# A change to a kernel

A Trainium2 kernel in raw Bass. Each change is traced through the code before it is run; then its result is given, and at the end why.

## The inputs

From the reference program:

~~~python
kernel_name = 'mk_vit_tower_d1_tok_img768_r4_a41bc5'
~~~

The reference program's inputs, by name, type and shape:

~~~text
x: float32 [16, 3, 96, 96]
L0_tok_conv_w: float32 [192, 3, 16, 16]
L0_tok_conv_b: float32 [192]
L0_tok_pos_table: float32 [1024, 192]
L0_attn_w_in: float32 [576, 192]
L0_attn_w_out: float32 [192, 192]
L0_ffn_Wg: float32 [128, 192]
L0_ffn_e_bias: float32 [128]
L0_ffn_W_gate_up: float32 [128, 192, 928]
L0_ffn_W_down: float32 [128, 464, 192]
L0_ffn_Wsg: float32 [192, 928]
L0_ffn_Wsu: float32 [192, 928]
L0_ffn_Wsd: float32 [928, 192]
~~~

## The kernel

This version passes the check below. Parts that the changes do not touch are left out, as marked.

~~~python
from contextlib import ExitStack
import numpy as np
import concourse.bass as bass
from concourse import mybir
F32 = mybir.dt.float32
BF16 = mybir.dt.bfloat16
I32 = mybir.dt.int32
U32 = mybir.dt.uint32
ALU = mybir.AluOpType
ACT = mybir.ActivationFunctionType
AX = mybir.AxisListType
RMAX = bass.bass_isa.ReduceOp.max
IMAGES, CHANNELS, SIDE, PATCH = 16, 3, 96, 16
GRID = SIDE // PATCH
SEQ = GRID * GRID
TOKENS = IMAGES * SEQ
PIXELS = CHANNELS * PATCH * PATCH
PIX_CHUNKS = PIXELS // 128
D = 192
HALF = D // 2
TABLE_SIDE = 32
TT = 96
NT = TOKENS // TT
HEADS, HD = 12, 16
HEADS_HALF = HEADS // 2
PAIRS = IMAGES // 2
SLOT = 64
ROW = HEADS * SEQ
REP = 3
GROUPS = HEADS // REP
E, TOPK, CAP, INNER = 128, 6, 192, 464
WIDE = 2 * INNER
DOWN_FULL = 3
DOWN_REST = INNER - DOWN_FULL * 128
KEPT_MAX = TOKENS * TOPK
XROWS = KEPT_MAX + TT
XCOLS = D + 2
ITEMS_MAX = E + KEPT_MAX // (TT + 1)
TABLE = ITEMS_MAX + 5
RING = 4
NOWHERE = 65536.0
ROUTE_SCALE = 2.5
MAGIC = 12582912.0
QMAX = 127.0
TINY = 1e-8
EPS = 1e-5
C_IDENT = 0
C_BEFORE = 128
C_ONES = 256
C_POS = 384
C_COUNT = C_POS + TOKENS
C_HEADK = C_COUNT + TABLE
C_HEADV = C_HEADK + HEADS_HALF * SEQ
C_INDEX = C_HEADV + D
C_END = C_INDEX + 2
def constants():
    c = np.zeros((128, C_END), np.float32)
    c[:, C_IDENT:C_IDENT + 128] = np.eye(128)
    c[:, C_BEFORE:C_BEFORE + 128] = np.triu(np.ones((128, 128)), 1)
    c[:, C_ONES:C_ONES + 128] = 1
    for t in range(TOKENS):
        c[t % SEQ, C_POS + t] = 1
    c[SEQ, C_POS:C_POS + TOKENS] = 1
    c[:, C_COUNT:C_COUNT + TABLE] = np.arange(TABLE)
    for p in range(HALF):
        h = p // HD
        c[p, C_HEADK + h * SEQ:C_HEADK + (h + 1) * SEQ] = 1
    for p in range(REP * SEQ):
        for h in range(HEADS):
            if h % REP == p // SEQ:
                c[p, C_HEADV + h * HD:C_HEADV + (h + 1) * HD] = 1
    c[:, C_INDEX] = np.arange(128)
    c[:, C_INDEX + 1] = np.arange(128) + TOKENS
    return c
def table_steps():
    edges = np.arange(1.0 / TABLE_SIDE, 1.0, 1.0 / TABLE_SIDE, dtype=np.float32)
    at = np.arange(0.0, 1.0 - 1e-6, 1.0 / GRID, dtype=np.float32)
    return [int(v) for v in np.searchsorted(edges, at, side="right")]
def vit_tower(nc, patches, conv_w, conv_b, pos_table, w_in, w_out, w_gate, e_bias,
              w_gate_up, w_down, ws_gate, ws_up, ws_down, consts, out):
    steps = table_steps()
    x_rows = nc.dram_tensor("x_rows", [XROWS, XCOLS], F32).ap()
    sums = nc.dram_tensor("sums", [TOKENS + TT, D], F32).ap()
    with ExitStack() as ctx:
        def sem(name):
            return ctx.enter_context(nc.semaphore(name))
        def keep(name, shape, dt=F32):
            return ctx.enter_context(nc.sbuf_tensor(name, shape, dt))
        cst = keep("cst", [128, C_END])
        ident = cst[:, C_IDENT:C_IDENT + 128]
        before = cst[:, C_BEFORE:C_BEFORE + 128]
# ... lines 92 to 104 left out
        zrow = keep("zrow", [TT, XCOLS])
# ... lines 106 to 109 left out
        ps = ctx.enter_context(nc.psum_tensor("ps", [128, 8, 512], F32))
        def bank_b(i, n):
            return ps[:, i, 0:n // 2].bitcast(BF16)
        with ExitStack() as part:
            def attn(name, shape, dt=F32):
                return part.enter_context(nc.sbuf_tensor(name, shape, dt))
# ... lines 116 to 146 left out
        def moe(name, shape, dt=F32):
            return ctx.enter_context(nc.sbuf_tensor(name, shape, dt))
# ... lines 149 to 165 left out
        ecol = moe("ecol", [128, 16])
# ... lines 167 to 170 left out
        tab = moe("tab", [1, 6, TABLE], I32)
        limit = moe("limit", [TT, TABLE + 1])
        r_gu = moe("r_gu", [HALF, RING, 2 * WIDE])
        r_d = moe("r_d", [128, RING, (DOWN_FULL + 1) * D])
        xt = moe("xt", [TT, XCOLS])
        xT = moe("xT", [HALF, 2, TT])
        silu_g = moe("silu_g", [TT, INNER])
        inner = moe("inner", [TT, INNER])
        innerT = moe("innerT", [128, DOWN_FULL + 1, TT])
        cur = moe("cur", [TT, 2])
        prev = moe("prev", [TT, 1])
        go = moe("go", [TT, 3])
        goal = moe("goal", [TT, 1], I32)
        yrow = moe("yrow", [TT, D])
        sh_g = moe("sh_g", [TT, INNER])
        sh_u = moe("sh_u", [TT, INNER])
        sh_i = moe("sh_i", [TT, INNER])
        sh_iT = moe("sh_iT", [128, DOWN_FULL + 1, TT])
        sh_y = moe("sh_y", [TT, NT, D])
        (WI_S, WI_I, WO_S, WO_I, Z_S, Z_I, Q_S, K_S, V_S, Q_I, K_I, V_I, S_U, S_S, S_I,
         A_S, A_I, C_U, C_S, C_I, Y_U, Y_S, Y_I, R_S, R_I, T0) = range(26)
        def col(i, p=128):
            return sc[0:p, i:i + 1]
        ld_conv, ld_pix, ld_const, ld_pos = sem("ld_conv"), [sem(f"ld_pix{i}") for i in range(2)], sem("ld_const"), sem("ld_pos")
# ... lines 195 to 222 left out
        sh_T_done, sh_T_ready, sh_y_done, sh_y_ready = sem("sh_T_done"), sem("sh_T_ready"), sem("sh_y_done"), sem("sh_y_ready")
        sums_ready, sums_stored = sem("sums_ready"), sem("sums_stored")
        gu_loaded, d_loaded, rest_loaded, weights_ready = sem("gu_loaded"), sem("d_loaded"), sem("rest_loaded"), sem("weights_ready")
        x_loaded, xT_done, xT_ready = sem("x_loaded"), sem("xT_done"), sem("xT_ready")
        g_done, u_done, silu_ready, inner_ready = sem("g_done"), sem("u_done"), sem("silu_ready"), sem("inner_ready")
        iT_done, iT_ready, yy_done, y_ready, y_added = sem("iT_done"), sem("iT_ready"), sem("yy_done"), sem("y_ready"), sem("y_added")
        noted, goal_step, y_taken = sem("noted"), sem("goal_step"), sem("y_taken")
        dve_chain = sem("dve_chain")
        stored = sem("stored")
        block = ctx.enter_context(nc.Block())
        @block.sync
        def _(sp):
            sp.dma_start(cw[:], conv_w).then_inc(ld_conv, 16)
            for i in range(2):
                half = slice(i * TOKENS // 2, (i + 1) * TOKENS // 2)
                sp.dma_start(xp[:, :, half], patches[:, :, half]).then_inc(ld_pix[i], 16)
            sp.dma_start(wi[:], w_in).then_inc(ld_wi, 16)
            sp.dma_start(wo[:], w_out).then_inc(ld_wo, 16)
            for i in range(2):
                part = slice(i * INNER, (i + 1) * INNER)
                sp.dma_start(sh_gu[:, i, :, 0:INNER], ws_gate[:, part].rearrange("(c p) n -> p c n", p=HALF)).then_inc(ld_shared, 16)
                sp.dma_start(sh_gu[:, i, :, INNER:WIDE], ws_up[:, part].rearrange("(c p) n -> p c n", p=HALF)).then_inc(ld_shared, 16)
                full = ws_down[i * INNER:i * INNER + DOWN_FULL * 128, :]
                sp.dma_start(sh_d[:, i, 0:DOWN_FULL, :], full.rearrange("(c p) n -> p c n", p=128)).then_inc(ld_shared, 16)
                sp.dma_start(sh_d[0:DOWN_REST, i, DOWN_FULL, :], ws_down[i * INNER + DOWN_FULL * 128:(i + 1) * INNER, :]).then_inc(ld_shared, 16)
            sp.wait_ge(tables_ready, 1)
            sp.wait_ge(rows_zeroed, 16)
            n_used = sp.value_load(tab[0:1, 4, 1:2], min_val=1, max_val=E)
            with sp.Fori(0, n_used) as i:
                expert = sp.value_load(tab[0:1, 2, bass.ds(i, 1)], min_val=0, max_val=E - 1)
                free_at = sp.value_load(tab[0:1, 3, bass.ds(i, 1)], min_val=1, max_val=ITEMS_MAX + 2)
                sp.wait_ge(yy_done, free_at)
                sp.nop()
                slot = i % RING
                sp.dma_start(r_gu[:, bass.ds(slot, 1), :].rearrange("p a (c n) -> p (a c) n", c=2),
                             w_gate_up[bass.ds(expert, 1)].rearrange("a (c p) n -> p (a c) n", p=HALF)).then_inc(gu_loaded, 16)
                sp.dma_start(r_d[:, bass.ds(slot, 1), 0:DOWN_FULL * D].rearrange("p a (c n) -> p (a c) n", n=D),
                             w_down[bass.ds(expert, 1), 0:DOWN_FULL * 128, :].rearrange("a (c p) n -> p (a c) n", p=128)).then_inc(d_loaded, 16)
                sp.dma_start(r_d[0:DOWN_REST, bass.ds(slot, 1), DOWN_FULL * D:(DOWN_FULL + 1) * D].rearrange("p a n -> p (a n)"),
                             w_down[bass.ds(expert, 1), DOWN_FULL * 128:INNER, :].rearrange("a p n -> p (a n)")).then_inc(rest_loaded, 16)
                sp.wait_ge(d_loaded, 16 * i + 16)
                sp.wait_ge(rest_loaded, 16 * i + 16)
                sp.wait_ge(gu_loaded, 16 * i + 16)
                sp.sem_inc(weights_ready, 1)
            n_items = sp.value_load(tab[0:1, 4, 0:1], min_val=1, max_val=ITEMS_MAX)
            sp.wait_ge(y_added, 16 * n_items + 32)
            sp.dma_start(out, sums[0:TOKENS, :]).then_inc(stored, 16)
            sp.wait_ge(stored, 16)
        @block.gpsimd
        def _(pool):
            pool.memset(am[:], 0.0).then_inc(zeroed, 1)
            pool.memset(magic[:], MAGIC).then_inc(zeroed, 1)
            pool.memset(q_q[:], 0.0).then_inc(zeroed, 1)
            pool.memset(aT[:], 0.0).then_inc(zeroed, 1)
            pool.memset(zrow[:], 0.0).then_inc(zeroed, 1)
            n = [0]
            def all_max(first, width=1):
                n[0] += 1
                pool.wait_ge(amax, n[0])
                pool.partition_all_reduce(gm[:, first:first + width], am[:, first:first + width], 128, RMAX).then_inc(gmax, 1)
            all_max(0)
            all_max(1)
            all_max(2)
            for kc in range(2):
                pool.wait_ge(zT_ready, 2 * kc + 2)
                pool.tensor_copy(z_rep[:, kc, :, :].rearrange("p b (a k) -> p b a k", a=REP),
                                 zT[:, kc, :].rearrange("p (b k) -> p b k", b=IMAGES).unsqueeze(2).to_broadcast([HALF, IMAGES, REP, SEQ])).then_inc(zrep_ready, 1)
            all_max(3, 3)
            all_max(6)
            all_max(7)
            all_max(8)
            all_max(9)
            all_max(10)
            pool.wait_ge(zeroed, 5)
            pool.dma_start(x_rows.rearrange("(a p) c -> p a c", p=TT),
                           zrow[:, :].unsqueeze(1).to_broadcast([TT, XROWS // TT, XCOLS])).then_inc(rows_zeroed, 16)
            pool.dma_start(sums[TOKENS:TOKENS + TT, :], zrow[:, 0:D]).then_inc(y_added, 16)
            def shared_product(n):
                pool.wait_ge(sh_silu, n + 1)
                pool.wait_ge(sh_u_ready, n + 1)
                if n >= 1:
                    pool.wait_ge(sh_T_done, n)
                pool.tensor_tensor(sh_i[:], sh_g[:], sh_u[:], ALU.mult).then_inc(sh_in_ready, 1)
            pool.wait_ge(z2_ready, 1)
            for k in range(TOPK):
                shared_product(k)
                pool.tensor_copy(pairs[:, :, k, 0:D], z2[:, :, :]).then_inc(zcopy_ready, 1)
            pool.wait_ge(rows_zeroed, 16)
            pool.wait_ge(zcopy_ready, TOPK)
            for i in range(NT):
                pool.wait_ge(pairs_ready, i + 1)
                for k in range(TOPK):
                    pool.indirect_dma_start(x_rows[:, :], bass.IndirectOffsetOnAxis(dest_i[:, i, k:k + 1], 0),
                                            pairs[:, i, k, :], None, bounds_check=XROWS - 1, oob_is_err=False).then_inc(scattered, 16)
                shared_product(TOPK + i)
            pool.wait_ge(tables_ready, 1)
            pool.wait_ge(sums_stored, 16)
            n_items = pool.value_load(tab[0:1, 4, 0:1], min_val=1, max_val=ITEMS_MAX)
            end = pool.snap(n_items + 1)
            last_row = pool.to_reg(TOKENS + TT - 1)
            with pool.Fori(0, end) as i:
                pool.wait_ge(y_added, 16 * i + 16)
                pool.wait_ge(y_ready, i + 2)
                pool.sem_inc(y_taken, 1)
                pool.indirect_dma_start(sums[:, :], bass.IndirectOffsetOnAxis(goal[:, 0:1], 0), yrow[:, :], None,
                                        bounds_check=last_row, compute_op=ALU.add).then_inc(y_added, 16)
        @block.scalar
        def _(act):
            act.dma_start(cst[:], consts).then_inc(ld_const, 16)
            for i in range(GRID):
                for a in range(2):
# ... lines 334 to 345 left out
            for i in range(3):
                act.wait_ge(conv_done, i + 1)
                act.activation(h[:, 2 * i:2 * i + 2, :], ps[0:TT, i, 0:2 * D].rearrange("p (a c) -> p a c", a=2), ACT.Copy).then_inc(h_ready, 1)
            act.wait_ge(var_ready, 1)
            act.activation(nrm[:, 1, :], nrm[:, 0, :], ACT.Sqrt).then_inc(std_ready, 1)
# ... lines 351 to 403 left out
            for g in range(4):
                kc, half = g // 2, g % 2
                act.wait_ge(z2T_done, g + 1)
                act.activation(z2T[:, kc, half * 288:(half + 1) * 288], ps[0:HALF, g, 0:288], ACT.Copy).then_inc(z2T_ready, 1)
            for i in range(2):
                n = 4 if i == 0 else 2
                act.wait_ge(logits_done, i + 1)
                act.activation(sig[:, 4 * i:4 * i + n, :], ps[0:TT, 4 + i, 0:n * E].rearrange("p (a c) -> p a c", a=n), ACT.Sigmoid).then_inc(sig_ready, 1)
            for t in range(NT):
                for half in range(2):
                    n = 2 * t + half
                    act.wait_ge(sh_gu_done, 2 * n + 1)
                    if n >= 1:
                        act.wait_ge(sh_in_ready, n)
                    act.activation(sh_g[:], ps[0:TT, 0, 0:INNER], ACT.Silu).then_inc(sh_silu, 1)
                    act.wait_ge(sh_gu_done, 2 * n + 2)
                    act.activation(sh_u[:], ps[0:TT, 1, 0:INNER], ACT.Copy).then_inc(sh_u_ready, 1)
                    act.wait_ge(sh_T_done, n + 1)
                    if n >= 1:
                        act.wait_ge(sh_y_done, n)
                    act.activation(sh_iT[:, 0:DOWN_FULL, :], ps[:, 2, 0:DOWN_FULL * TT].rearrange("p (a c) -> p a c", c=TT), ACT.Copy).then_inc(sh_T_ready, 1)
                    act.activation(sh_iT[0:DOWN_REST, DOWN_FULL, :], ps[0:DOWN_REST, 2, DOWN_FULL * TT:(DOWN_FULL + 1) * TT], ACT.Copy).then_inc(sh_T_ready, 1)
                act.wait_ge(sh_y_done, 2 * t + 2)
                act.activation(sh_y[:, t, :], ps[0:TT, 3, 0:D], ACT.Copy).then_inc(sh_y_ready, 1)
            act.wait_ge(sums_ready, 1)
            act.dma_start(sums[0:TOKENS, :].rearrange("(t p) d -> p t d", p=TT), sh_y[:, :, :]).then_inc(sums_stored, 16)
            act.wait_ge(tables_ready, 1)
            act.wait_ge(scattered, 16 * NT * TOPK)
            n_items = act.value_load(tab[0:1, 4, 0:1], min_val=1, max_val=ITEMS_MAX)
            first_row = act.value_load(tab[0:1, 1, 0:1], min_val=0, max_val=KEPT_MAX)
            act.dma_start(xt[:, :], x_rows[bass.ds(first_row, TT), :]).then_inc(x_loaded, 16)
            act.wait_ge(xT_done, 1)
            act.activation(xT[:, :, :], ps[0:HALF, 4, 0:2 * TT].rearrange("p (a c) -> p a c", a=2), ACT.Copy).then_inc(xT_ready, 1)
            act.sem_inc(silu_ready, 1)
            act.wait_ge(noted, 1)
            with act.Fori(0, n_items + 1) as i:
                next_row = act.value_load(tab[0:1, 1, bass.ds(i + 1, 1)], min_val=0, max_val=KEPT_MAX)
                act.dma_start(xt[:, :], x_rows[bass.ds(next_row, TT), :]).then_inc(x_loaded, 16)
                act.wait_ge(g_done, i + 1)
                act.wait_ge(inner_ready, i + 1)
                act.activation(silu_g[:], ps[0:TT, 0, 0:INNER], ACT.Silu).then_inc(silu_ready, 1)
                act.wait_ge(xT_done, i + 2)
                act.activation(xT[:, :, :], ps[0:HALF, 4, 0:2 * TT].rearrange("p (a c) -> p a c", a=2), ACT.Copy).then_inc(xT_ready, 1)
                act.wait_ge(noted, i + 2)
                act.nop()
        @block.tensor
        def _(pe):
            pe.wait_ge(ld_conv, 16)
            pe.wait_ge(ld_const, 16)
            pe.wait_ge(ld_pos, 16 * (2 * GRID + 1))
            for t in range(NT):
# ... lines 455 to 460 left out
                if t % 2:
                    mm.then_inc(conv_done, 1)
            def turned(src, first_bank, ready, done):
                pe.wait_ge(ready, 1)
                for g in range(4):
                    kc, half = g // 2, g % 2
                    for j in range(3):
                        mm = pe.transpose(ps[0:HALF, first_bank + g, j * TT:(j + 1) * TT],
                                          src[:, 3 * half + j, kc * HALF:(kc + 1) * HALF], ident[0:TT, 0:TT])
                    mm.then_inc(done, 1)
# ... lines 471 to 606 left out
            pe.matmul(ps[0:TT, 7, 0:TABLE], lim_col[:, 0, :], oh[:, 0, :], start=True, stop=False)
            pe.matmul(ps[0:TT, 7, 0:TABLE], lim_col[:, 1, :], oh[:, 1, :], start=False, stop=True).then_inc(table_done, 1)
            for n in range(8, 12):
                shared(n)
            pe.wait_ge(tables_ready, 1)
            pe.wait_ge(sh_T_ready, 24)
            pe.wait_ge(sh_y_ready, NT)
            n_items = pe.value_load(tab[0:1, 4, 0:1], min_val=1, max_val=ITEMS_MAX)
            pe.wait_ge(x_loaded, 16)
            def turn_x():
                for kc in range(2):
                    mm = pe.transpose(ps[0:HALF, 4, kc * TT:(kc + 1) * TT], xt[:, kc * HALF:(kc + 1) * HALF], ident[0:TT, 0:TT])
                mm.then_inc(xT_done, 1)
            turn_x()
            pe.sem_inc(yy_done, 1)
            with pe.Fori(0, n_items + 1) as i:
                order = pe.value_load(tab[0:1, 0, bass.ds(i, 1)], min_val=0, max_val=E - 1)
                slot = order % RING
                gu = r_gu[:, bass.ds(slot, 1), :].rearrange("p a n -> p (a n)")
                pe.wait_ge(weights_ready, order + 1)
                pe.wait_ge(xT_ready, i + 1)
                pe.wait_ge(silu_ready, i + 1)
                for kc in range(2):
                    mm = pe.matmul(ps[0:TT, 0, 0:INNER], xT[:, kc, :], gu[:, kc * WIDE:kc * WIDE + INNER], start=(kc == 0), stop=(kc == 1))
                mm.then_inc(g_done, 1)
                pe.wait_ge(inner_ready, i + 1)
                for j in range(DOWN_FULL):
                    pe.transpose(ps[:, 2, j * TT:(j + 1) * TT], inner[:, j * 128:(j + 1) * 128], ident[0:TT, 0:TT])
                pe.transpose(ps[0:DOWN_REST, 2, DOWN_FULL * TT:(DOWN_FULL + 1) * TT], inner[:, DOWN_FULL * 128:INNER],
                             ident[0:TT, 0:TT]).then_inc(iT_done, 1)
                for kc in range(2):
                    mm = pe.matmul(ps[0:TT, 1, 0:INNER], xT[:, kc, :], gu[:, kc * WIDE + INNER:(kc + 1) * WIDE], start=(kc == 0), stop=(kc == 1))
                mm.then_inc(u_done, 1)
                pe.wait_ge(x_loaded, 16 * i + 32)
                turn_x()
                pe.wait_ge(iT_ready, 2 * i + 2)
                dn = pe.value_load(tab[0:1, 5, bass.ds(i, 1)], min_val=0, max_val=E - 1)
                pe.wait_ge(weights_ready, dn + 1)
                pe.wait_ge(y_ready, i + 1)
                dslot = dn % RING
                wd = r_d[:, bass.ds(dslot, 1), :].rearrange("p a n -> p (a n)")
                for j in range(DOWN_FULL + 1):
                    rows = 128 if j < DOWN_FULL else DOWN_REST
                    mm = pe.matmul(ps[0:TT, 3, 0:D], innerT[0:rows, j, :], wd[0:rows, j * D:(j + 1) * D],
                                   start=(j == 0), stop=(j == DOWN_FULL))
                mm.then_inc(yy_done, 1)
        @block.vector
        def _(dve):
            chain = [0]
            def link(ins):
                chain[0] += 1
                ins.then_inc(dve_chain, 1)
                dve.wait_ge(dve_chain, chain[0])
            scales = [0]
            def scale(first, unit, size, inverse, n):
                scales[0] += 1
                dve.wait_ge(gmax, n)
                if unit is None:
                    link(dve.tensor_scalar(col(T0), gm[:, first:first + 1], TINY, None, ALU.max))
                else:
                    link(dve.tensor_scalar(col(T0), gm[:, first:first + 1], col(unit), TINY, ALU.mult, ALU.max))
                link(dve.tensor_scalar(col(size), col(T0), 1.0 / QMAX, None, ALU.mult))
                link(dve.reciprocal(col(inverse), col(size)))
                if unit is not None:
                    link(dve.tensor_tensor(col(inverse), col(inverse), col(unit), ALU.mult))
            def root(var, std, t1, t2, n):
                dve.wait_ge(std_ready, n)
                link(dve.reciprocal(t1, std))
                link(dve.tensor_tensor(t2, var, t1, ALU.mult))
                link(dve.tensor_tensor(t1, t2, std, ALU.add))
                link(dve.tensor_scalar(t2, t1, 0.5, None, ALU.mult))
                link(dve.reciprocal(t2, t2))
# ... lines 679 to 696 left out
            def layer_norm(dst, ready, n):
                for t in range(NT):
                    ins = dve.bn_stats(stat[:, t, :], h[:, t, :])
                link(ins)
                for t in range(NT):
                    ins = dve.bn_aggr(mv[:, t, :], stat[:, t, :])
                link(ins)
                dve.tensor_scalar(nrm[:, 0, :], mv[:, :, 1], EPS, None, ALU.add).then_inc(var_ready, 1)
                root(nrm[:, 0, :], nrm[:, 1, :], nrm[:, 2, :], nrm[:, 3, :], n)
                for t in range(NT):
                    ins = dve.tensor_scalar(dst[:, t, :], h[:, t, :], mv[:, t, 0:1], nrm[:, 3, t:t + 1], ALU.subtract, ALU.mult)
                ins.then_inc(ready, 1)
# ... lines 709 to 833 left out
            for t in range(NT):
# ... lines 835 to 855 left out
                if t == 0:
# ... lines 857 to 868 left out
                    dve.tensor_copy(lim_col[:, 0, :], ecol[:, 0:1].to_broadcast([128, TT]))
                    dve.tensor_copy(lim_col[:, 1, :], ecol[:, 15:16].to_broadcast([128, TT])).then_inc(hot_ready, 1)
            dve.wait_ge(table_done, 1)
            dve.memset(tab[:, 4, :], 0)
            dve.memset(tab[:, 5, 0:1], 0)
            link(dve.memset(limit[:, 0:1], 0.0))
            dve.tensor_copy(tab[:, 0, :], ps[0:1, 4, 0:TABLE])
            dve.tensor_copy(tab[:, 5, 1:TABLE], ps[0:1, 4, 0:TABLE - 1])
            dve.tensor_copy(tab[:, 1, :], ps[0:1, 5, 0:TABLE])
            dve.tensor_copy(tab[:, 2, :], ps[0:1, 5, 256:256 + TABLE])
            dve.tensor_scalar(tab[:, 3, :], ps[0:1, 4, 256:256 + TABLE], 1.0, None, ALU.add)
            dve.tensor_copy(tab[:, 4, 0:2], ps[0:1, 6, 0:2])
            dve.tensor_copy(limit[:, 1:TABLE + 1], ps[0:TT, 7, 0:TABLE]).then_inc(tables_ready, 1)
            dve.wait_ge(sh_y_ready, NT)
            dve.tensor_tensor(sh_y[:], sh_y[:], h[:], ALU.add).then_inc(sums_ready, 1)
            dve.memset(prev[:], 0.0)
            dve.memset(inner[:], 0.0).then_inc(inner_ready, 1)
            dve.wait_ge(x_loaded, 16)
            dve.tensor_copy(cur[:], xt[:, D:D + 2]).then_inc(noted, 1)
            dve.wait_ge(tables_ready, 1)
            dve.sem_inc(y_ready, 1)
            n_items = dve.value_load(tab[0:1, 4, 0:1], min_val=1, max_val=ITEMS_MAX)
            slot_index = cst[0:TT, C_INDEX:C_INDEX + 1]
            dummy_row = cst[0:TT, C_INDEX + 1:C_INDEX + 2]
            with dve.Fori(0, n_items + 1) as i:
                dve.wait_ge(iT_done, i + 1)
                dve.tensor_copy(innerT[:, 0:DOWN_FULL, :], ps[:, 2, 0:DOWN_FULL * TT].rearrange("p (a c) -> p a c", c=TT)).then_inc(iT_ready, 1)
                dve.tensor_copy(innerT[0:DOWN_REST, DOWN_FULL, :], ps[0:DOWN_REST, 2, DOWN_FULL * TT:(DOWN_FULL + 1) * TT]).then_inc(iT_ready, 1)
                dve.wait_ge(y_added, 16 * i + 16)
                dve.tensor_tensor(go[:, 0:1], slot_index, limit[:, bass.ds(i, 1)], ALU.is_lt).then_inc(goal_step, 1)
                dve.wait_ge(goal_step, 3 * i + 1)
                dve.wait_ge(noted, i + 1)
                dve.tensor_scalar(go[:, 1:2], prev[:], dummy_row, go[:, 0:1], ALU.subtract, ALU.mult).then_inc(goal_step, 1)
                dve.wait_ge(goal_step, 3 * i + 2)
                dve.tensor_tensor(goal[:], go[:, 1:2], dummy_row, ALU.add).then_inc(goal_step, 1)
                dve.wait_ge(u_done, i + 1)
                dve.wait_ge(silu_ready, i + 2)
                dve.scalar_tensor_tensor(inner[:], ps[0:TT, 1, 0:INNER], cur[:, 0:1], silu_g[:], ALU.mult, ALU.mult).then_inc(inner_ready, 1)
                dve.wait_ge(yy_done, i + 2)
                dve.wait_ge(goal_step, 3 * i + 3)
                dve.tensor_copy(yrow[:], ps[0:TT, 3, 0:D]).then_inc(y_ready, 1)
                dve.wait_ge(x_loaded, 16 * i + 32)
                dve.wait_ge(inner_ready, i + 2)
                dve.tensor_copy(prev[:], cur[:, 1:2]).then_inc(dve_chain, 1)
                dve.wait_ge(dve_chain, i + (chain[0] + 1))
                dve.tensor_copy(cur[:], xt[:, D:D + 2]).then_inc(noted, 1)
_NAMES = ["patches", "conv_w", "conv_b", "pos_table", "w_in", "w_out", "w_gate", "e_bias",
          "w_gate_up", "w_down", "ws_gate", "ws_up", "ws_down", "consts"]
def kernel(x, L0_tok_conv_w, L0_tok_conv_b, L0_tok_pos_table, L0_attn_w_in, L0_attn_w_out, L0_ffn_Wg,
           L0_ffn_e_bias, L0_ffn_W_gate_up, L0_ffn_W_down, L0_ffn_Wsg, L0_ffn_Wsu, L0_ffn_Wsd):
    import concourse.bacc as bacc
    from concourse.bass_utils import run_bass_kernel_spmd
    def halves(w):
        return np.ascontiguousarray(np.asarray(w).T.reshape(2, HALF, -1).transpose(1, 0, 2))
    x = np.asarray(x).reshape(IMAGES, CHANNELS, GRID, PATCH, GRID, PATCH).transpose(1, 3, 5, 0, 2, 4)
    values = [
        np.ascontiguousarray(x.reshape(128, PIX_CHUNKS, TOKENS)),
        np.ascontiguousarray(np.asarray(L0_tok_conv_w).reshape(D, PIXELS).T.reshape(128, PIX_CHUNKS, D)),
        np.asarray(L0_tok_conv_b).reshape(1, D),
        np.asarray(L0_tok_pos_table),
        halves(L0_attn_w_in), halves(L0_attn_w_out), halves(L0_ffn_Wg),
        np.asarray(L0_ffn_e_bias), np.asarray(L0_ffn_W_gate_up), np.asarray(L0_ffn_W_down),
        np.asarray(L0_ffn_Wsg), np.asarray(L0_ffn_Wsu), np.asarray(L0_ffn_Wsd), constants(),
    ]
    nc = bacc.Bacc("TRN2", target_bir_lowering=False, num_devices=1)
    arrays, args = {}, []
    for name, a in zip(_NAMES, values):
        arrays[f"in_{name}"] = np.ascontiguousarray(a)
        args.append(nc.dram_tensor(f"in_{name}", a.shape, mybir.dt.from_np(a.dtype), kind="ExternalInput").ap())
    out = nc.dram_tensor("out_h", (IMAGES, SEQ, D), F32, kind="ExternalOutput").ap()
    vit_tower(nc, *args, out.rearrange("a b c -> (a b) c"))
    result = run_bass_kernel_spmd(nc, [arrays], core_ids=[0])
    return result.results[0]["out_h"]
~~~

## The check

Each version is built for the chip and then run in the instruction-level simulator with its race detector on. The run must end, and the outputs must be finite and agree with the reference within bounds. A version can fail by a data race, a semaphore race, a deadlock, NaN or inf, wrong values, a read of memory that it has not written, or a refusal by the build. The simulator fills memory that was never written with NaN and refuses most reads of bytes that still belong to an earlier tile.

## Change 1, to the kernel above

~~~diff
--- before.py
+++ after.py
@@ -36,7 +36,8 @@
 XROWS = KEPT_MAX + TT
 XCOLS = D + 2
 ITEMS_MAX = E + KEPT_MAX // (TT + 1)
-TABLE = ITEMS_MAX + 5
+PASSES_MAX = ITEMS_MAX // 2 + 1
+TABLE = ITEMS_MAX + 7
 RING = 4
 NOWHERE = 65536.0
 ROUTE_SCALE = 2.5
@@ -52,7 +53,7 @@
 C_HEADK = C_COUNT + TABLE
 C_HEADV = C_HEADK + HEADS_HALF * SEQ
 C_INDEX = C_HEADV + D
-C_END = C_INDEX + 2
+C_END = C_INDEX + 3
 def constants():
     c = np.zeros((128, C_END), np.float32)
     c[:, C_IDENT:C_IDENT + 128] = np.eye(128)
@@ -70,7 +71,7 @@
             if h % REP == p // SEQ:
                 c[p, C_HEADV + h * HD:C_HEADV + (h + 1) * HD] = 1
     c[:, C_INDEX] = np.arange(128)
-    c[:, C_INDEX + 1] = np.arange(128) + TOKENS
+    c[:, C_INDEX + 2] = np.arange(128) + TOKENS
     return c
 def table_steps():
     edges = np.arange(1.0 / TABLE_SIDE, 1.0, 1.0 / TABLE_SIDE, dtype=np.float32)
@@ -80,7 +81,7 @@
               w_gate_up, w_down, ws_gate, ws_up, ws_down, consts, out):
     steps = table_steps()
     x_rows = nc.dram_tensor("x_rows", [XROWS, XCOLS], F32).ap()
-    sums = nc.dram_tensor("sums", [TOKENS + TT, D], F32).ap()
+    sums = [nc.dram_tensor(name, [TOKENS + TT, D], F32).ap() for name in ("sums_even", "sums_odd")]
     with ExitStack() as ctx:
         def sem(name):
             return ctx.enter_context(nc.semaphore(name))
@@ -172,16 +173,16 @@
         limit = moe("limit", [TT, TABLE + 1])
         r_gu = moe("r_gu", [HALF, RING, 2 * WIDE])
         r_d = moe("r_d", [128, RING, (DOWN_FULL + 1) * D])
-        xt = moe("xt", [TT, XCOLS])
+        xt = moe("xt", [TT, 2, XCOLS])
         xT = moe("xT", [HALF, 2, TT])
         silu_g = moe("silu_g", [TT, INNER])
         inner = moe("inner", [TT, INNER])
         innerT = moe("innerT", [128, DOWN_FULL + 1, TT])
-        cur = moe("cur", [TT, 2])
-        prev = moe("prev", [TT, 1])
-        go = moe("go", [TT, 3])
-        goal = moe("goal", [TT, 1], I32)
-        yrow = moe("yrow", [TT, D])
+        cur = moe("cur", [TT, 2, 2])
+        go = moe("go", [TT, 2])
+        goal = moe("goal", [TT, 2], I32)
+        yrow = moe("yrow", [TT, 2, D])
+        last = moe("last", [TT, 2, NT, D])
         sh_g = moe("sh_g", [TT, INNER])
         sh_u = moe("sh_u", [TT, INNER])
         sh_i = moe("sh_i", [TT, INNER])
@@ -223,10 +224,15 @@
         sh_T_done, sh_T_ready, sh_y_done, sh_y_ready = sem("sh_T_done"), sem("sh_T_ready"), sem("sh_y_done"), sem("sh_y_ready")
         sums_ready, sums_stored = sem("sums_ready"), sem("sums_stored")
         gu_loaded, d_loaded, rest_loaded, weights_ready = sem("gu_loaded"), sem("d_loaded"), sem("rest_loaded"), sem("weights_ready")
-        x_loaded, xT_done, xT_ready = sem("x_loaded"), sem("xT_done"), sem("xT_ready")
-        g_done, u_done, silu_ready, inner_ready = sem("g_done"), sem("u_done"), sem("silu_ready"), sem("inner_ready")
-        iT_done, iT_ready, yy_done, y_ready, y_added = sem("iT_done"), sem("iT_ready"), sem("yy_done"), sem("y_ready"), sem("y_added")
-        noted, goal_step, y_taken = sem("noted"), sem("goal_step"), sem("y_taken")
+        def both(name):
+            return [sem(name + "_even"), sem(name + "_odd")]
+        first_x, first_xT = sem("first_x"), sem("first_xT")
+        x_loaded, xT_done, xT_ready = both("x_loaded"), both("xT_done"), both("xT_ready")
+        g_done, u_done, silu_ready, inner_ready = both("g_done"), both("u_done"), both("silu_ready"), both("inner_ready")
+        iT_done, iT_ready, y_ready, y_added = both("iT_done"), both("iT_ready"), both("y_ready"), both("y_added")
+        noted, far_ready, goal_ready, y_taken = both("noted"), both("far_ready"), both("goal_ready"), sem("y_taken")
+        yy_done, bank_zeroed = sem("yy_done"), sem("bank_zeroed")
+        last_loaded, last_added = both("last_loaded"), sem("last_added")
         dve_chain = sem("dve_chain")
         stored = sem("stored")
         block = ctx.enter_context(nc.Block())
@@ -253,7 +259,7 @@
                 free_at = sp.value_load(tab[0:1, 3, bass.ds(i, 1)], min_val=1, max_val=ITEMS_MAX + 2)
                 sp.wait_ge(yy_done, free_at)
                 sp.nop()
-                slot = i % RING
+                slot = (i + 1) % RING
                 sp.dma_start(r_gu[:, bass.ds(slot, 1), :].rearrange("p a (c n) -> p (a c) n", c=2),
                              w_gate_up[bass.ds(expert, 1)].rearrange("a (c p) n -> p (a c) n", p=HALF)).then_inc(gu_loaded, 16)
                 sp.dma_start(r_d[:, bass.ds(slot, 1), 0:DOWN_FULL * D].rearrange("p a (c n) -> p (a c) n", n=D),
@@ -264,9 +270,13 @@
                 sp.wait_ge(rest_loaded, 16 * i + 16)
                 sp.wait_ge(gu_loaded, 16 * i + 16)
                 sp.sem_inc(weights_ready, 1)
-            n_items = sp.value_load(tab[0:1, 4, 0:1], min_val=1, max_val=ITEMS_MAX)
-            sp.wait_ge(y_added, 16 * n_items + 32)
-            sp.dma_start(out, sums[0:TOKENS, :]).then_inc(stored, 16)
+            passes = sp.value_load(tab[0:1, 4, 2:3], min_val=1, max_val=PASSES_MAX)
+            for j in range(2):
+                sp.wait_ge(y_added[j], 16 * passes + 16)
+                sp.sem_inc(weights_ready, 1)
+                sp.dma_start(last[:, j, :, :], sums[j][0:TOKENS, :].rearrange("(t p) d -> p t d", p=TT)).then_inc(last_loaded[j], 16)
+            sp.wait_ge(last_added, 1)
+            sp.dma_start(out.rearrange("(t p) d -> p t d", p=TT), last[:, 0, :, :]).then_inc(stored, 16)
             sp.wait_ge(stored, 16)
         @block.gpsimd
         def _(pool):
@@ -296,7 +306,9 @@
             pool.wait_ge(zeroed, 5)
             pool.dma_start(x_rows.rearrange("(a p) c -> p a c", p=TT),
                            zrow[:, :].unsqueeze(1).to_broadcast([TT, XROWS // TT, XCOLS])).then_inc(rows_zeroed, 16)
-            pool.dma_start(sums[TOKENS:TOKENS + TT, :], zrow[:, 0:D]).then_inc(y_added, 16)
+            pool.dma_start(sums[0][TOKENS:TOKENS + TT, :], zrow[:, 0:D]).then_inc(y_added[0], 16)
+            pool.dma_start(sums[1].rearrange("(a p) d -> p a d", p=TT),
+                           zrow[:, 0:D].unsqueeze(1).to_broadcast([TT, NT + 1, D])).then_inc(y_added[1], 16)
             def shared_product(n):
                 pool.wait_ge(sh_silu, n + 1)
                 pool.wait_ge(sh_u_ready, n + 1)
@@ -317,15 +329,18 @@
                 shared_product(TOPK + i)
             pool.wait_ge(tables_ready, 1)
             pool.wait_ge(sums_stored, 16)
-            n_items = pool.value_load(tab[0:1, 4, 0:1], min_val=1, max_val=ITEMS_MAX)
-            end = pool.snap(n_items + 1)
+            passes = pool.value_load(tab[0:1, 4, 2:3], min_val=1, max_val=PASSES_MAX)
             last_row = pool.to_reg(TOKENS + TT - 1)
-            with pool.Fori(0, end) as i:
-                pool.wait_ge(y_added, 16 * i + 16)
-                pool.wait_ge(y_ready, i + 2)
-                pool.sem_inc(y_taken, 1)
-                pool.indirect_dma_start(sums[:, :], bass.IndirectOffsetOnAxis(goal[:, 0:1], 0), yrow[:, :], None,
-                                        bounds_check=last_row, compute_op=ALU.add).then_inc(y_added, 16)
+            with pool.Fori(0, passes) as i:
+                now = pool.snap(i + 1)
+                soon = pool.snap(i + 2)
+                for j in range(2):
+                    q = 1 - j
+                    pool.wait_ge(y_added[q], 16 * now)
+                    pool.wait_ge(y_ready[q], (now, soon)[j])
+                    pool.sem_inc(y_taken, 1)
+                    pool.indirect_dma_start(sums[q][:, :], bass.IndirectOffsetOnAxis(goal[:, q:q + 1], 0), yrow[:, q, :], None,
+                                            bounds_check=last_row, compute_op=ALU.add).then_inc(y_added[q], 16)
         @block.scalar
         def _(act):
             act.dma_start(cst[:], consts).then_inc(ld_const, 16)
@@ -426,26 +441,28 @@
                 act.wait_ge(sh_y_done, 2 * t + 2)
                 act.activation(sh_y[:, t, :], ps[0:TT, 3, 0:D], ACT.Copy).then_inc(sh_y_ready, 1)
             act.wait_ge(sums_ready, 1)
-            act.dma_start(sums[0:TOKENS, :].rearrange("(t p) d -> p t d", p=TT), sh_y[:, :, :]).then_inc(sums_stored, 16)
+            act.dma_start(sums[0][0:TOKENS, :].rearrange("(t p) d -> p t d", p=TT), sh_y[:, :, :]).then_inc(sums_stored, 16)
             act.wait_ge(tables_ready, 1)
             act.wait_ge(scattered, 16 * NT * TOPK)
-            n_items = act.value_load(tab[0:1, 4, 0:1], min_val=1, max_val=ITEMS_MAX)
-            first_row = act.value_load(tab[0:1, 1, 0:1], min_val=0, max_val=KEPT_MAX)
-            act.dma_start(xt[:, :], x_rows[bass.ds(first_row, TT), :]).then_inc(x_loaded, 16)
-            act.wait_ge(xT_done, 1)
-            act.activation(xT[:, :, :], ps[0:HALF, 4, 0:2 * TT].rearrange("p (a c) -> p a c", a=2), ACT.Copy).then_inc(xT_ready, 1)
-            act.sem_inc(silu_ready, 1)
-            act.wait_ge(noted, 1)
-            with act.Fori(0, n_items + 1) as i:
-                next_row = act.value_load(tab[0:1, 1, bass.ds(i + 1, 1)], min_val=0, max_val=KEPT_MAX)
-                act.dma_start(xt[:, :], x_rows[bass.ds(next_row, TT), :]).then_inc(x_loaded, 16)
-                act.wait_ge(g_done, i + 1)
-                act.wait_ge(inner_ready, i + 1)
-                act.activation(silu_g[:], ps[0:TT, 0, 0:INNER], ACT.Silu).then_inc(silu_ready, 1)
-                act.wait_ge(xT_done, i + 2)
-                act.activation(xT[:, :, :], ps[0:HALF, 4, 0:2 * TT].rearrange("p (a c) -> p a c", a=2), ACT.Copy).then_inc(xT_ready, 1)
-                act.wait_ge(noted, i + 2)
-                act.nop()
+            passes = act.value_load(tab[0:1, 4, 2:3], min_val=1, max_val=PASSES_MAX)
+            for j in range(2):
+                row_j = act.value_load(tab[0:1, 1, j:j + 1], min_val=0, max_val=KEPT_MAX)
+                act.dma_start(xt[:, j, :], x_rows[bass.ds(row_j, TT), :]).then_inc((first_x, x_loaded[1])[j], 16)
+            act.wait_ge(first_xT, 1)
+            act.activation(xT[:, :, :], ps[0:HALF, 4, 0:2 * TT].rearrange("p (a c) -> p a c", a=2), ACT.Copy).then_inc(xT_ready[0], 1)
+            act.sem_inc(silu_ready[1], 1)
+            with act.Fori(0, passes) as i:
+                now = act.snap(i + 1)
+                for j in range(2):
+                    next_row = act.value_load(tab[0:1, 1, bass.ds(2 * i + (j + 2), 1)], min_val=0, max_val=KEPT_MAX)
+                    act.wait_ge(g_done[j], now)
+                    act.wait_ge(inner_ready[1 - j], now)
+                    act.activation(silu_g[:], ps[0:TT, 0, 0:INNER], ACT.Silu).then_inc(silu_ready[j], 1)
+                    act.wait_ge(noted[j], now)
+                    act.nop()
+                    act.dma_start(xt[:, j, :], x_rows[bass.ds(next_row, TT), :]).then_inc(x_loaded[j], 16)
+                    act.wait_ge(xT_done[1 - j], now)
+                    act.activation(xT[:, :, :], ps[0:HALF, 4, 0:2 * TT].rearrange("p (a c) -> p a c", a=2), ACT.Copy).then_inc(xT_ready[1 - j], 1)
         @block.tensor
         def _(pe):
             pe.wait_ge(ld_conv, 16)
@@ -611,45 +628,51 @@
             pe.wait_ge(tables_ready, 1)
             pe.wait_ge(sh_T_ready, 24)
             pe.wait_ge(sh_y_ready, NT)
-            n_items = pe.value_load(tab[0:1, 4, 0:1], min_val=1, max_val=ITEMS_MAX)
-            pe.wait_ge(x_loaded, 16)
-            def turn_x():
+            passes = pe.value_load(tab[0:1, 4, 2:3], min_val=1, max_val=PASSES_MAX)
+            def turn_x(j, done):
                 for kc in range(2):
-                    mm = pe.transpose(ps[0:HALF, 4, kc * TT:(kc + 1) * TT], xt[:, kc * HALF:(kc + 1) * HALF], ident[0:TT, 0:TT])
-                mm.then_inc(xT_done, 1)
-            turn_x()
+                    mm = pe.transpose(ps[0:HALF, 4, kc * TT:(kc + 1) * TT], xt[:, j, kc * HALF:(kc + 1) * HALF], ident[0:TT, 0:TT])
+                mm.then_inc(done, 1)
+            pe.wait_ge(first_x, 16)
+            turn_x(0, first_xT)
             pe.sem_inc(yy_done, 1)
-            with pe.Fori(0, n_items + 1) as i:
-                order = pe.value_load(tab[0:1, 0, bass.ds(i, 1)], min_val=0, max_val=E - 1)
-                slot = order % RING
-                gu = r_gu[:, bass.ds(slot, 1), :].rearrange("p a n -> p (a n)")
-                pe.wait_ge(weights_ready, order + 1)
-                pe.wait_ge(xT_ready, i + 1)
-                pe.wait_ge(silu_ready, i + 1)
-                for kc in range(2):
-                    mm = pe.matmul(ps[0:TT, 0, 0:INNER], xT[:, kc, :], gu[:, kc * WIDE:kc * WIDE + INNER], start=(kc == 0), stop=(kc == 1))
-                mm.then_inc(g_done, 1)
-                pe.wait_ge(inner_ready, i + 1)
-                for j in range(DOWN_FULL):
-                    pe.transpose(ps[:, 2, j * TT:(j + 1) * TT], inner[:, j * 128:(j + 1) * 128], ident[0:TT, 0:TT])
-                pe.transpose(ps[0:DOWN_REST, 2, DOWN_FULL * TT:(DOWN_FULL + 1) * TT], inner[:, DOWN_FULL * 128:INNER],
-                             ident[0:TT, 0:TT]).then_inc(iT_done, 1)
-                for kc in range(2):
-                    mm = pe.matmul(ps[0:TT, 1, 0:INNER], xT[:, kc, :], gu[:, kc * WIDE + INNER:(kc + 1) * WIDE], start=(kc == 0), stop=(kc == 1))
-                mm.then_inc(u_done, 1)
-                pe.wait_ge(x_loaded, 16 * i + 32)
-                turn_x()
-                pe.wait_ge(iT_ready, 2 * i + 2)
-                dn = pe.value_load(tab[0:1, 5, bass.ds(i, 1)], min_val=0, max_val=E - 1)
-                pe.wait_ge(weights_ready, dn + 1)
-                pe.wait_ge(y_ready, i + 1)
-                dslot = dn % RING
-                wd = r_d[:, bass.ds(dslot, 1), :].rearrange("p a n -> p (a n)")
-                for j in range(DOWN_FULL + 1):
-                    rows = 128 if j < DOWN_FULL else DOWN_REST
-                    mm = pe.matmul(ps[0:TT, 3, 0:D], innerT[0:rows, j, :], wd[0:rows, j * D:(j + 1) * D],
-                                   start=(j == 0), stop=(j == DOWN_FULL))
-                mm.then_inc(yy_done, 1)
+            pe.wait_ge(bank_zeroed, 1)
+            with pe.Fori(0, passes) as i:
+                now = pe.snap(i + 1)
+                x_now = pe.snap(16 * now)
+                order = [None, None]
+                for j in range(2):
+                    q = 1 - j
+                    order[j] = pe.value_load(tab[0:1, 0, bass.ds(2 * i + j, 1)], min_val=0, max_val=E)
+                    gu = r_gu[:, bass.ds(order[j] % RING, 1), :].rearrange("p a n -> p (a n)")
+                    pe.wait_ge(weights_ready, order[j])
+                    pe.wait_ge(xT_ready[j], now)
+                    pe.wait_ge(silu_ready[q], now)
+                    for kc in range(2):
+                        mm = pe.matmul(ps[0:TT, 0, 0:INNER], xT[:, kc, :], gu[:, kc * WIDE:kc * WIDE + INNER], start=(kc == 0), stop=(kc == 1))
+                    mm.then_inc(g_done[j], 1)
+                    pe.wait_ge(inner_ready[q], now)
+                    for c in range(DOWN_FULL):
+                        pe.transpose(ps[:, 2, c * TT:(c + 1) * TT], inner[:, c * 128:(c + 1) * 128], ident[0:TT, 0:TT])
+                    pe.transpose(ps[0:DOWN_REST, 2, DOWN_FULL * TT:(DOWN_FULL + 1) * TT], inner[:, DOWN_FULL * 128:INNER],
+                                 ident[0:TT, 0:TT]).then_inc(iT_done[q], 1)
+                    for kc in range(2):
+                        mm = pe.matmul(ps[0:TT, 1, 0:INNER], xT[:, kc, :], gu[:, kc * WIDE + INNER:(kc + 1) * WIDE], start=(kc == 0), stop=(kc == 1))
+                    mm.then_inc(u_done[j], 1)
+                    pe.wait_ge(x_loaded[q], x_now)
+                    turn_x(q, xT_done[q])
+                    if j == 0:
+                        down = pe.value_load(tab[0:1, 5, bass.ds(2 * i, 1)], min_val=0, max_val=E)
+                    else:
+                        down = order[0]
+                    wd = r_d[:, bass.ds(down % RING, 1), :].rearrange("p a n -> p (a n)")
+                    pe.wait_ge(iT_ready[q], now)
+                    pe.wait_ge(y_ready[j], now)
+                    for c in range(DOWN_FULL + 1):
+                        rows = 128 if c < DOWN_FULL else DOWN_REST
+                        mm = pe.matmul(ps[0:TT, 3, 0:D], innerT[0:rows, c, :], wd[0:rows, c * D:(c + 1) * D],
+                                       start=(c == 0), stop=(c == DOWN_FULL))
+                    mm.then_inc(yy_done, 1)
         @block.vector
         def _(dve):
             chain = [0]
@@ -870,48 +893,60 @@
                     dve.tensor_copy(lim_col[:, 1, :], ecol[:, 15:16].to_broadcast([128, TT])).then_inc(hot_ready, 1)
             dve.wait_ge(table_done, 1)
             dve.memset(tab[:, 4, :], 0)
-            dve.memset(tab[:, 5, 0:1], 0)
+            dve.memset(tab[:, 5, 0:1], 1)
+            link(dve.tensor_scalar(ecol[0:1, 5:6], ps[0:1, 6, 0:1], 0.5, -0.25, ALU.mult, ALU.add))
+            link(dve.tensor_scalar(ecol[0:1, 5:6], ecol[0:1, 5:6], MAGIC, MAGIC - 1.0, ALU.add, ALU.subtract))
             link(dve.memset(limit[:, 0:1], 0.0))
-            dve.tensor_copy(tab[:, 0, :], ps[0:1, 4, 0:TABLE])
-            dve.tensor_copy(tab[:, 5, 1:TABLE], ps[0:1, 4, 0:TABLE - 1])
+            dve.tensor_scalar(tab[:, 0, :], ps[0:1, 4, 0:TABLE], 1.0, None, ALU.add)
+            dve.tensor_scalar(tab[:, 5, 1:TABLE], ps[0:1, 4, 0:TABLE - 1], 1.0, None, ALU.add)
             dve.tensor_copy(tab[:, 1, :], ps[0:1, 5, 0:TABLE])
             dve.tensor_copy(tab[:, 2, :], ps[0:1, 5, 256:256 + TABLE])
             dve.tensor_scalar(tab[:, 3, :], ps[0:1, 4, 256:256 + TABLE], 1.0, None, ALU.add)
             dve.tensor_copy(tab[:, 4, 0:2], ps[0:1, 6, 0:2])
+            dve.tensor_copy(tab[:, 4, 2:3], ecol[0:1, 5:6])
             dve.tensor_copy(limit[:, 1:TABLE + 1], ps[0:TT, 7, 0:TABLE]).then_inc(tables_ready, 1)
             dve.wait_ge(sh_y_ready, NT)
             dve.tensor_tensor(sh_y[:], sh_y[:], h[:], ALU.add).then_inc(sums_ready, 1)
-            dve.memset(prev[:], 0.0)
-            dve.memset(inner[:], 0.0).then_inc(inner_ready, 1)
-            dve.wait_ge(x_loaded, 16)
-            dve.tensor_copy(cur[:], xt[:, D:D + 2]).then_inc(noted, 1)
+            dve.wait_ge(sh_T_ready, 24)
+            dve.memset(ps[:, 2, 0:(DOWN_FULL + 1) * TT], 0.0).then_inc(bank_zeroed, 1)
+            link(dve.memset(cur[:, 1, :], 0.0))
+            dve.memset(inner[:], 0.0).then_inc(inner_ready[1], 1)
+            slot_index = cst[0:TT, C_INDEX:C_INDEX + 1]
+            no_and_dummy = cst[0:TT, C_INDEX + 1:C_INDEX + 3]
+            dummy_row = cst[0:TT, C_INDEX + 2:C_INDEX + 3]
+            dve.wait_ge(first_x, 16)
+            dve.tensor_tensor(cur[:, 0, :], xt[:, 0, D:D + 2], no_and_dummy, ALU.subtract).then_inc(noted[0], 1)
             dve.wait_ge(tables_ready, 1)
-            dve.sem_inc(y_ready, 1)
-            n_items = dve.value_load(tab[0:1, 4, 0:1], min_val=1, max_val=ITEMS_MAX)
-            slot_index = cst[0:TT, C_INDEX:C_INDEX + 1]
-            dummy_row = cst[0:TT, C_INDEX + 1:C_INDEX + 2]
-            with dve.Fori(0, n_items + 1) as i:
-                dve.wait_ge(iT_done, i + 1)
-                dve.tensor_copy(innerT[:, 0:DOWN_FULL, :], ps[:, 2, 0:DOWN_FULL * TT].rearrange("p (a c) -> p a c", c=TT)).then_inc(iT_ready, 1)
-                dve.tensor_copy(innerT[0:DOWN_REST, DOWN_FULL, :], ps[0:DOWN_REST, 2, DOWN_FULL * TT:(DOWN_FULL + 1) * TT]).then_inc(iT_ready, 1)
-                dve.wait_ge(y_added, 16 * i + 16)
-                dve.tensor_tensor(go[:, 0:1], slot_index, limit[:, bass.ds(i, 1)], ALU.is_lt).then_inc(goal_step, 1)
-                dve.wait_ge(goal_step, 3 * i + 1)
-                dve.wait_ge(noted, i + 1)
-                dve.tensor_scalar(go[:, 1:2], prev[:], dummy_row, go[:, 0:1], ALU.subtract, ALU.mult).then_inc(goal_step, 1)
-                dve.wait_ge(goal_step, 3 * i + 2)
-                dve.tensor_tensor(goal[:], go[:, 1:2], dummy_row, ALU.add).then_inc(goal_step, 1)
-                dve.wait_ge(u_done, i + 1)
-                dve.wait_ge(silu_ready, i + 2)
-                dve.scalar_tensor_tensor(inner[:], ps[0:TT, 1, 0:INNER], cur[:, 0:1], silu_g[:], ALU.mult, ALU.mult).then_inc(inner_ready, 1)
-                dve.wait_ge(yy_done, i + 2)
-                dve.wait_ge(goal_step, 3 * i + 3)
-                dve.tensor_copy(yrow[:], ps[0:TT, 3, 0:D]).then_inc(y_ready, 1)
-                dve.wait_ge(x_loaded, 16 * i + 32)
-                dve.wait_ge(inner_ready, i + 2)
-                dve.tensor_copy(prev[:], cur[:, 1:2]).then_inc(dve_chain, 1)
-                dve.wait_ge(dve_chain, i + (chain[0] + 1))
-                dve.tensor_copy(cur[:], xt[:, D:D + 2]).then_inc(noted, 1)
+            dve.sem_inc(y_ready[0], 1)
+            for j in range(2):
+                dve.sem_inc(goal_ready[j], 1)
+            passes = dve.value_load(tab[0:1, 4, 2:3], min_val=1, max_val=PASSES_MAX)
+            with dve.Fori(0, passes) as i:
+                now = dve.snap(i + 1)
+                soon = dve.snap(i + 2)
+                x_now = dve.snap(16 * now)
+                for j in range(2):
+                    q = 1 - j
+                    dve.wait_ge(iT_done[q], now)
+                    dve.tensor_copy(innerT[:, :, :], ps[:, 2, 0:(DOWN_FULL + 1) * TT].rearrange("p (a c) -> p a c", c=TT)).then_inc(iT_ready[q], 1)
+                    dve.wait_ge(u_done[j], now)
+                    dve.wait_ge(silu_ready[j], (now, soon)[j])
+                    dve.wait_ge(noted[j], now)
+                    dve.scalar_tensor_tensor(inner[:], ps[0:TT, 1, 0:INNER], cur[:, j, 0:1], silu_g[:], ALU.mult, ALU.mult).then_inc(inner_ready[j], 1)
+                    dve.wait_ge(y_added[q], x_now)
+                    dve.wait_ge(goal_ready[q], now)
+                    dve.scalar_tensor_tensor(go[:, q:q + 1], limit[:, bass.ds(2 * i + j, 1)], slot_index, cur[:, q, 1:2], ALU.is_gt, ALU.mult).then_inc(far_ready[q], 1)
+                    dve.wait_ge(far_ready[q], now)
+                    dve.tensor_tensor(goal[:, q:q + 1], go[:, q:q + 1], dummy_row, ALU.add).then_inc(goal_ready[q], 1)
+                    dve.wait_ge(x_loaded[q], x_now)
+                    dve.wait_ge(inner_ready[q], now)
+                    dve.tensor_tensor(cur[:, q, :], xt[:, q, D:D + 2], no_and_dummy, ALU.subtract).then_inc(noted[q], 1)
+                    dve.wait_ge(yy_done, 2 * i + (j + 2))
+                    dve.wait_ge(goal_ready[q], soon)
+                    dve.tensor_copy(yrow[:, q, :], ps[0:TT, 3, 0:D]).then_inc(y_ready[q], 1)
+            for j in range(2):
+                dve.wait_ge(last_loaded[j], 16)
+            dve.tensor_tensor(last[:, 0, :, :], last[:, 0, :, :], last[:, 1, :, :], ALU.add).then_inc(last_added, 1)
 _NAMES = ["patches", "conv_w", "conv_b", "pos_table", "w_in", "w_out", "w_gate", "e_bias",
           "w_gate_up", "w_down", "ws_gate", "ws_up", "ws_down", "consts"]
 def kernel(x, L0_tok_conv_w, L0_tok_conv_b, L0_tok_pos_table, L0_attn_w_in, L0_attn_w_out, L0_ffn_Wg,
~~~

### Trace

1. The hunks in order.
- Constants: `TABLE` goes from 168 to 170 (`ITEMS_MAX` = 128 + 3456//97 = 163) and `PASSES_MAX` = 82. `cst` gains a zero column at `C_INDEX + 1`, and the dummy rows move to `C_INDEX + 2`.
- DRAM: `sums` becomes two tensors.
- SBUF: `xt`, `cur`, `goal`, `yrow` get two halves, `last` is new, `prev` is gone.
- Semaphores: most loop semaphores become even/odd pairs; `first_x`, `first_xT`, `bank_zeroed`, `last_loaded`, `last_added` are new.
- SP: ring slot `(i + 1) % RING`, a new ending through `last`.
- Pool, ACT, PE, DVE: loops over `passes` with two steps each. `tab` rows 0 and 5 carry order + 1, and `tab[4,2]` holds `passes`. Bank 2 is memset and `innerT` is filled by one copy.

2. Trip count. `0.5n - 0.25`, plus MAGIC, minus `MAGIC - 1.0` gives round(0.5n - 0.25) + 1. MAGIC = 1.5·2^23 has spacing 1, so `MAGIC - 1.0` is exact. n=1: 0.25 rounds to 0, passes 1, steps 0..1. n=2: 0.75 gives 2 passes, steps 0..3. n=163: 81.25 gives 82. Item k-1 is brought down and scattered in step k, so step n must exist. Odd n has n+1 steps, even n has n+2. Both suffice. The two scalar instructions are linked, and the `tab[:, 4, 2:3]` copy comes after them.

3. Index bounds at i=81: `tab[0]` index 163, `tab[1]` index 2·81+1+2 = 165 < 170, `limit` index 163 < 171. `passes` ≤ 82 matches `max_val`. The bank 5 read ends at 256+170 = 426 < 512.

4. Do SP and PE agree on slots? Expert 0 goes to slot 1, and PE reads `order % RING` with order+1 = 1. Expert 3 goes to slot 0 on both sides. Step 0's down product has `tab[5,0]` = 1, so slot 1, loaded because PE has waited `weights_ready` ≥ 1. The wait on `dn + 1` is removed. For j=1 `down = order[0]` was waited for in the same pass, and for j=0 it is the previous step's order. `yy_done` still reads k+2 after step k, so `free_at` keeps its meaning.

5. Gate, silu and inner. Starts: `inner_ready[1]` = 1, `silu_ready[1]` = 1, `xT_ready[0]` = 1.
- Step 0: PE needs `xT_ready[0]` 1 and `silu_ready[1]` 1, both there. ACT waits `g_done[0]` 1 and `inner_ready[1]` 1, giving `silu_ready[0]` = 1. DVE waits exactly that and gives `inner_ready[0]` = 1.
- Step 1: PE needs `silu_ready[0]` 1. DVE needs `silu_ready[1]` `soon` = 2, the start value plus ACT's step 1.
- Step 2: `inner_ready[1]` ≥ 2 needs DVE's step 1. Banks 0 and 1 are thus rewritten only after their readers.

6. `xt`. Row 0 raises `first_x`; row 1 raises `x_loaded[1]` to 16. Step 0 turns `xt[1]` after 16, and ACT reloads `xt[0]` after `first_xT` and `noted[0]` 1. Step 1 turns `xt[0]` at `x_loaded[0]` 16. ACT reloads `xt[1]` after `noted[1]` 1, with `xT_done[1]` already waited for in step 0. Step 2 asks `x_loaded[1]` 32. One load per half is in flight, so the 16-count hazard of two DMAs sharing a semaphore, described on the Trainium skill's "DMA: Bandwidth & Descriptors" page, does not arise. `xT` is rewritten after `xT_done[1 - j]`, which follows both matmul groups in PE order; bank 4 is rewritten after PE's `xT_ready[j]` wait.

7. Is `cur` the right item? `cur[0]` is item 0 and `cur[1]` is zero at step 0. Step 0 then writes item 1 to `cur[1]`; step 1 uses it for inner and `cur[0]` for the goal, then loads item 2 into `cur[0]`. Before each write DVE has waited `inner_ready[q]` (step 2: 2) and `far_ready[q]`, which cover the readers. Reads are fenced by `noted[j]`, and the goal read by the preceding step's wait. Same-engine RAW is therefore semaphored throughout.

8. Goal: `(limit > slot) * (dest - dummy) + dummy`, integers exact in fp32. `limit[k]` belongs to item k-1, of parity q. `goal_ready[q]` starts at 1; the waits are `now` and then `soon`. Rewriting `goal[q]` and `yrow[q]` waits `y_added[q]` 16·now, so the prior scatter has landed.

9. Scatter. Step 0, q=1: `y_added[1]` 16 from the zeroing of 7·96 = 672 rows, `y_ready[1]` 1. Step 1, q=0: `y_ready[0]` 2 = start plus the step 1 copy. Accumulates on one tensor are serialised by `y_added[q]`; the two that may overlap go to different tensors. `sums[0]` real rows are covered by `sums_stored`. At the end each count is 16 + 16·passes, what SP waits for. The extra `weights_ready` increments come after every scatter, and a scatter in the last steps implies PE has passed its weight waits.

10. Bank 2. The copy takes all 128 partitions, and partitions 80..127 of columns 288..383 are not written by the last transpose. Are they NaN? The memset to 0.0 covers columns 0..383, after `sh_T_ready` 24, which ends the shared use of that bank by PE and ACT. PE waits `bank_zeroed`. The product still reads only 80 rows. `iT_ready` now rises once per step, and PE waits `now`.

11. Bank 3: step k+1 waits `y_ready` of its own j, which the step k copy raised. `innerT` is rewritten after DVE's previous `yy_done` wait (step 0: 2, met by the start plus one).

12. Deadlock? In step 0 DVE reaches `noted[1]` before waiting for `yy_done`, and ACT's step 1 wait needs only that. PE's down product needs `iT_ready[1]` and `y_ready[0]`, both early. No cycle shows.

13. Even n adds step n+1, which reads `tab[0]` at n+1 and `limit[n+1]`, item n's limit. The one-hot lines behind them are left out. Each order load is bounded by E, and item n must carry no valid rows; the printed lines show neither a fault nor a proof.

14. Ending. `last` is loaded per parity, DVE adds after both 16s, and SP stores after `last_added`. Shapes [96, 6, 192] match 576 rows. `last` adds 9,216 bytes per partition and everything else about 2 KB. Printed buffers stay well below 208 KiB, but the full total cannot be formed. Semaphores grow by roughly 20; their total is partly left out.

15. Weighing. No race, missing wait or short count was found. The riskiest new access is the full read of bank 2, closed by `bank_zeroed`; the paired `y_ready`/`y_added` counts also close. What remains open is item n's hidden limit for even n, with wrong values if nonzero, and space. The forecast is a pass.

Verdict before the run: it passes the check (chance of passing: 82 in 100).

### Result

The version failed with a semaphore race.

~~~text
SemaphoreRace: The program ends on core 0 but no engine of the core is ordered after these semaphore increments. Wait for each on core 0 before the program ends (a plain Pool drain also waits for Pool's own DMAs):
  semaphore $194 x_loaded_odd: Activation (I-821) (incremented it to 320)
~~~

## Trying a fix

The message names `x_loaded_odd`, raised to 320 by Activation, with no engine ordered after that increment when the program ends. The load of row 1 raises `x_loaded[1]` to 16, and step j=1 of every pass adds 16 by reloading `xt[:, 1, :]`, so the final count is 16 + 16·passes. The value 320 means 19 passes. PE and DVE wait for this semaphore only in step j=0, at `x_now` = 16·now, at most 304. The last reload is therefore never awaited. The old loop's `16 * i + 32` waits counted every load; the split into halves dropped the last. `x_loaded[0]` ends at 16·passes, which step j=1 awaits. A repair can supply one wait for 16·passes + 16. SP's ending suits it, because `passes` and that same expression are already used there.

~~~diff
--- before.py
+++ after.py
@@ -276,4 +276,5 @@
                 sp.sem_inc(weights_ready, 1)
                 sp.dma_start(last[:, j, :, :], sums[j][0:TOKENS, :].rearrange("(t p) d -> p t d", p=TT)).then_inc(last_loaded[j], 16)
+            sp.wait_ge(x_loaded[1], 16 * passes + 16)
             sp.wait_ge(last_added, 1)
             sp.dma_start(out.rearrange("(t p) d -> p t d", p=TT), last[:, 0, :, :]).then_inc(stored, 16)
~~~

For 19 passes SP now waits for 320, exactly the count that the last load reaches, so that increment is ordered before the end. ACT issues this load after `noted[1]` and needs nothing from SP's ending, so no new cycle arises. The message lists no other semaphore. What remains is a fault it hid: with an even item count the extra step uses item n's limit, whose source is left out, and wrong values could show. The space total is unchanged. Chance of passing: 88 in 100.

The patched version passed the check.

The pass confirms that the missing wait on `x_loaded[1]` was the only fault the check met; the patched version was not run on a chip. The added wait cures the fault: it orders the program's end after the last load and takes back no part of the split. It gives up only the freedom to store `out` while that load is in flight. ACT, after its loop, is another place for it.

## Why change 1 failed

The rule comes from the message: before the program ends, some engine must be ordered after every DMA's semaphore increment. The load issued in the last j = 1 step is a prefetch that nothing consumes, so no wait made for its data covers it. Before the change, PE's turn and DVE's `cur` copy ran once more on the last prefetch, and their waits protected these lines.

On a chip (not run) the output does not use this load. The last scatter, the `last` loads and the store follow ACT's last Silu, which stands just before the load in ACT's order, so it has likely landed. Nothing guarantees that. The Trainium skill's "DMA: Bandwidth & Descriptors" page wants a semaphore at 0 at first DMA use; what harm a late increment would do is unclear.

The trace in hindsight. Step 6 was incomplete. It stopped at "Step 2 asks `x_loaded[1]` 32" and did not follow the last pass, where a load of `xt[1]` meets no later turn. ACT's `act.dma_start(xt[:, j, :], x_rows[bass.ds(next_row, TT), :]).then_inc(x_loaded[j], 16)` runs unconditionally, at j = 1 of the last pass too.

The removed loop gave the clue: its prefetch was unconditional as well, but the same trip waited for it on PE and on DVE.

Step 9 made this end count for `y_added` alone, and step 14 went over the ending without `x_loaded`. At the first of the extra `weights_ready` increments SP has waited, of the two `y_added`, only for `y_added[0]`. This does no harm, because PE has passed its weight waits by then. Step 15's claim that no "missing wait or short count was found" did not hold.

Step 13's open question about item n's limit stands on lines that the patched version keeps unchanged. It caused no wrong values in the check, but 19 passes fit n = 36 and n = 37 alike, so the run does not show that the even case was met.

To carry over. When a prefetching loop is split into even and odd semaphores, compare each DMA semaphore's final count with the largest value any engine waits for, in the last trip or after it. A last prefetch with no consumer must either not be issued or be covered, before the program ends, by a wait or, for Pool's own DMAs, by a plain Pool drain.
